# A change to a kernel

A Trainium2 kernel in raw Bass. Each change is traced through the code before it is run; then its result is given, and at the end why.

## The reference

~~~python
import numpy as np
import jax
import jax.numpy as jnp
def _softmax(x, axis=-1):
    return jax.nn.softmax(x, axis=axis)
def _gelu(x):
    return jax.nn.gelu(x, approximate=True)
def _silu(x):
    return jax.nn.silu(x)
def _sigmoid(x):
    return jax.nn.sigmoid(x)
def _layernorm(x, axis=-1, eps=1e-05):
    m = jnp.mean(x, axis=axis, keepdims=True)
    v = jnp.var(x, axis=axis, keepdims=True)
    return (x - m) / jnp.sqrt(v + eps)
def _scatter_add(tgt, idx, src, axis=0):
    return tgt.at[idx].add(src)
def _segment_sum(src, seg, n):
    return jax.ops.segment_sum(src, seg, n)
kernel_name = 'mk_cond_resid_d1_seqx_r4_7cbe75'
def setup_inputs(seed: int=0):
    np.random.seed(seed)
    _w = jnp.asarray
    def _rec_inputs():
        import jax
        import jax.numpy as jnp
        _rk = jax.random.key(seed)
        x = 7.22e-05 + 1 * jax.random.normal(jax.random.fold_in(_rk, 1), (32, 256, 256), jnp.float32)
        _lenS = 256 - jax.random.randint(jax.random.fold_in(_rk, 7), (32,), 0, max(1, 256 // 4) + 1, jnp.int32)
        _lenS2 = 256 - jax.random.randint(jax.random.fold_in(_rk, 8), (32,), 0, max(1, 256 // 4) + 1, jnp.int32)
        cond_8 = jax.random.uniform(jax.random.fold_in(_rk, 11), (32, 8), jnp.float32, 0.0, 0.999837)
        return (x, cond_8)
    x, cond_8 = _rec_inputs()
    def _L0_cond_setup():
        import jax, jax.numpy as jnp
        import numpy as np
        key = jax.random.key(seed)
        k1, k2, k3, k4, k5 = jax.random.split(key, 5)
        B, N, T, O, G = (32, 64, 256, 256, 8)
        x = jax.random.normal(k1, (B, N, T), dtype=jnp.float32)
        y = jax.random.uniform(k2, (B, G), dtype=jnp.float32)
        weight = jax.random.normal(k3, (G, O, T), dtype=jnp.float32) * (1.0 / np.sqrt(T))
        mask = jax.random.uniform(k4, (O, T), dtype=jnp.float32)
        bias = jax.random.normal(k5, (O,), dtype=jnp.float32)
        return {'x': x, 'y': y, 'weight': weight, 'mask': mask, 'bias': bias}
    _L0_cond_all = _L0_cond_setup()
    _L0_cond_in = {k: v for k, v in _L0_cond_all.items() if k in ('weight', 'mask', 'bias')}
    del _L0_cond_all
    return {'x': x, 'cond_8': cond_8, 'L0_cond_weight': _L0_cond_in['weight'], 'L0_cond_mask': _L0_cond_in['mask'], 'L0_cond_bias': _L0_cond_in['bias']}
def reference(x, cond_8, L0_cond_weight, L0_cond_mask, L0_cond_bias):
    import jax
    import jax.numpy as jnp
    def _L0_cond_ref(x, y, weight, mask, bias):
        import jax, jax.numpy as jnp
        import numpy as np
        masked_w = weight * mask[None, :, :]
        w_bot = jnp.einsum('bg,got->bot', y, masked_w)
        return jnp.einsum('bnt,bot->bno', x, w_bot) + bias
    x = x + _L0_cond_ref(x, cond_8, L0_cond_weight, L0_cond_mask, L0_cond_bias)
    return x
_drawn_inputs = setup_inputs
def setup_inputs(seed=0):
    import zlib
    import numpy as np
    out = dict(_drawn_inputs(seed))
    spreads = {}
    factors = {}
    for name, (base, spread) in spreads.items():
        noise = np.random.default_rng([zlib.crc32(name.encode()), seed]).standard_normal(out[name].shape)
        drawn = base * np.exp(spread * noise) if base else spread * noise
        out[name] = jnp.asarray(drawn.astype(out[name].dtype))
    for name, factor in factors.items():
        out[name] = (out[name] * factor).astype(out[name].dtype)
    return out
~~~

## The kernel

This version passes the check below.

~~~python
from contextlib import ExitStack
import concourse.bass as bass
from concourse import mybir
P = 128
F32 = mybir.dt.float32
F32R = mybir.dt.float32r
BF16 = mybir.dt.bfloat16
ALU = mybir.AluOpType
ACT = mybir.ActivationFunctionType
AX_X = mybir.AxisListType.X
AX_XY = mybir.AxisListType.XY
BANK = 512
TILES = 4
ROWS = P // TILES
XS = 8
OS = 4
TS = 4
WS = 4
QU = 4
WARM = 2
def conditional_residual(nc, x, cond, weight, mask, bias, out):
    B, N, T = x.shape
    G, O, _ = weight.shape
    R = P // G
    RT = R // TILES
    KC = T // P
    J = N // P
    PAIRS = B // 2
    CHUNKS = O // (R * QU)
    UNITS = CHUNKS * KC
    PAIR = 2 * J * T
    RUNS = UNITS * TILES * QU
    SPAN = O // CHUNKS
    assert O == N == T and QU * B * R == 2 * PAIR == 4 * BANK and J * O == BANK
    assert QU * T == PAIR and CHUNKS == OS == TILES == 4 and RUNS * 2 * RT == PAIR == 2 * KC * O
    assert KC == 2 and SPAN * 2 == P and QU * RT * 2 == ROWS and QU * B * RT == BANK
    x_dram = x.rearrange("(i b) (p j) t -> i p b (j t)", b=2, j=J)
    out_dram = out.rearrange("(i b) (p j) o -> i p b (j o)", b=2, j=J)
    weight_dram = weight.rearrange("g (c r q) t -> c r g (q t)", r=R, q=QU)
    mask_dram = mask.rearrange("(c r q) t -> c r (q t)", r=R, q=QU)
    with ExitStack() as ctx:
        def sb(name, shape, dt=F32):
            return ctx.enter_context(nc.sbuf_tensor(name, shape, dt))
        def psum(name, shape):
            return ctx.enter_context(nc.psum_tensor(name, shape, F32))
        def sem(name):
            return ctx.enter_context(nc.semaphore(name))
        w_raw = sb("w_raw", [P, RUNS, B, RT])
        w_hi = sb("w_hi", [P, WS, 2, KC * O], F32R)
        w_lo = sb("w_lo", [P, WS, 2, KC * O], F32R)
        weights = sb("weights", [P, CHUNKS, PAIR])
        y = sb("y", [P, B, RT])
        x_ring = sb("x_ring", [P, XS, PAIR])
        out_ring = sb("out_ring", [P, OS, PAIR])
        xt_hi = sb("xt_hi", [P, TS, KC, 2, J, P], F32R)
        xt_lo = sb("xt_lo", [P, TS, KC, 2, J, P], F32R)
        bias_rows = sb("bias_rows", [P, O])
        bias_wide = sb("bias_wide", [P, 2 * J, O])
        ident = sb("ident", [P, P])
        one_at = sb("one_at", [P, SPAN + P], BF16)
        one_of = sb("one_of", [P, QU, B, RT], BF16)
        firsts = sb("firsts", [P, ROWS])
        cond_rows = sb("cond_rows", [B, G])
        cond_wide = sb("cond_wide", [B, R, G])
        diag = sb("diag", [P, RT])
        slots = psum("slots", [P, 4, PAIR])
        def transposes(i):
            return slots[:, 2 * (i % 2) + 1, :]
        def products(i):
            return slots[:, 2 * (i % 2), :]
        yt_psum = slots[:, 3, 0:B]
        cond_loaded = sem("cond_loaded")
        bias_loaded = sem("bias_loaded")
        bias_widened = sem("bias_widened")
        ident_zeroed = sem("ident_zeroed")
        ident_ready = sem("ident_ready")
        firsts_ready = sem("firsts_ready")
        one_zeroed = sem("one_zeroed")
        one_ready = sem("one_ready")
        cond_widened = sem("cond_widened")
        yt_ready = sem("yt_ready")
        diag_ready = sem("diag_ready")
        y_ready = sem("y_ready")
        first_loaded = [sem(f"first_loaded{h}") for h in range(2)]
        chunk_loaded = [sem(f"chunk_loaded{c}") for c in range(1, CHUNKS)]
        masked_by_dve = sem("masked_by_dve")
        masked_by_pool = sem("masked_by_pool")
        unit_ready = sem("unit_ready")
        raw_by_act = sem("raw_by_act")
        raw_by_dve = sem("raw_by_dve")
        w_hi_ready = sem("w_hi_ready")
        w_lo_first = sem("w_lo_first")
        w_lo_ready = sem("w_lo_ready")
        x_loaded = [sem(f"x_loaded{s}") for s in range(XS)]
        stored = [sem(f"stored{s}") for s in range(OS)]
        transposed = sem("transposed")
        xt_hi_ready = sem("xt_hi_ready")
        xt_lo_ready = sem("xt_lo_ready")
        products_ready = sem("products_ready")
        half_ready = sem("half_ready")
        half_done = sem("half_done")
        evacuated = sem("evacuated")
        block = ctx.enter_context(nc.Block())
        HALF = PAIR // 2
        def raw_slot(u, s):
            flat = w_raw[:].rearrange("p m b r -> p (m b r)")
            return flat[:, (2 * u + s) * PAIR:(2 * u + s + 1) * PAIR]
        def parts(i):
            high, low = (w[:, i % WS].rearrange("p b (m r) -> p m b r", r=RT) for w in (w_hi, w_lo))
            return w_raw[:, :, 2 * i:2 * i + 2, :], high, low
        @block.sync
        def _(sp):
            def load_pair(i):
                sp.dma_start(x_ring[:, i % XS, :].rearrange("p (b f) -> p b f", b=2),
                             x_dram[i]).then_inc(x_loaded[i % XS], 16)
            sp.dma_start(cond_rows[:], cond).then_inc(cond_loaded, 16)
            for h in range(2):
                cols = slice(h * HALF, (h + 1) * HALF)
                sp.dma_start(weights[:, 0, cols], weight_dram[0, :, :, cols]).then_inc(first_loaded[h], 16)
            for c in range(1, CHUNKS):
                sp.dma_start(weights[:, c, :], weight_dram[c]).then_inc(chunk_loaded[c - 1], 16)
            load_pair(0)
            load_pair(1)
            sp.dma_start(bias_rows[:], bias.rearrange("(a o) -> a o", a=1).broadcast_to([P, O])).then_inc(bias_loaded, 16)
            for i in range(2, XS):
                load_pair(i)
            for i in range(XS, PAIRS):
                sp.wait_ge(transposed, i - XS + 1)
                load_pair(i)
            for s in range(OS):
                sp.wait_ge(stored[s], 16 * (PAIRS // OS + (s == OS - 1)))
        @block.gpsimd
        def _(pool):
            nc.gpsimd.memset(ident[:], 0.0).then_inc(ident_zeroed, 1)
            pool.wait_ge(ident_zeroed, 1)
            nc.gpsimd.affine_select(out=ident[:], in_=ident[:], compare_op=ALU.not_equal, fill=1.0, base=0,
                                    pattern=[[-1, P]], channel_multiplier=1).then_inc(ident_ready, 1)
            nc.gpsimd.memset(one_at[:], 0.0).then_inc(one_zeroed, 1)
            pool.wait_ge(ident_ready, 1)
            pool.wait_ge(one_zeroed, 1)
            nc.gpsimd.tensor_copy(
                one_at[:, SPAN:2 * SPAN].rearrange("p (i r q) -> p i r q", i=TILES, q=QU),
                ident[:].rearrange("p (i f) -> p i f", i=TILES)[:, :, 0:QU * RT].rearrange("p i (q r) -> p i r q", r=RT),
            ).then_inc(one_ready, 1)
            pool.wait_ge(firsts_ready, 1)
            nc.gpsimd.tensor_copy(
                one_of[:], firsts[:, 0:QU * RT].rearrange("p (q r) -> p q r", r=RT).unsqueeze(2).broadcast_to([P, QU, B, RT]),
            ).then_inc(one_ready, 1)
            pool.wait_ge(chunk_loaded[1], 32)
            nc.gpsimd.tensor_tensor(weights[:, 2, :], weights[:, 2, :], out_ring[:, 2, :],
                                    ALU.mult).then_inc(masked_by_pool, 1)
            pool.wait_ge(bias_loaded, 16)
            nc.gpsimd.tensor_copy(bias_wide[:], bias_rows[:].unsqueeze(1).broadcast_to([P, 2 * J, O])
                                  ).then_inc(bias_widened, 1)
            for i in range(1, PAIRS):
                pool.wait_ge(w_hi_ready, i + 1)
                raw, high, low = parts(i)
                nc.gpsimd.tensor_tensor(low, raw, high.bitcast(F32), ALU.subtract).then_inc(w_lo_ready, 1)
        @block.tensor
        def _(pe):
            def transpose_pair(i):
                if i < 2:
                    pe.wait_ge(raw_by_dve, UNITS - 1 + i)
                else:
                    pe.wait_ge(xt_lo_ready, i - 1)
                pe.wait_ge(x_loaded[i % XS], 16 * (i // XS + 1))
                src = x_ring[:, i % XS, :].rearrange("p (b j t) -> p b j t", b=2, j=J)
                dst = transposes(i).rearrange("p (k b j n) -> p k b j n", k=KC, b=2, j=J)
                for k in range(KC):
                    for b in range(2):
                        for j in range(J):
                            last = nc.tensor.transpose(dst[:, k, b, j, :], src[:, b, j, k * P:(k + 1) * P], ident[:])
                last.then_inc(transposed, 1)
            def weigh_unit(u):
                c, k = u // KC, u % KC
                whole = slots[:, 2 * (u % 2):2 * (u % 2) + 2, :].rearrange("p s f -> p (s f)")
                diagonal = k == c * KC // CHUNKS
                if u >= 2:
                    pe.wait_ge(raw_by_act, u - 1)
                    pe.wait_ge(raw_by_dve, u - 1)
                if k == 0:
                    if c == 0:
                        pe.wait_ge(masked_by_dve, 2)
                    elif c == 1:
                        pe.wait_ge(masked_by_dve, 3)
                    elif c == 2:
                        pe.wait_ge(masked_by_pool, 1)
                    else:
                        pe.wait_ge(masked_by_dve, 4)
                if diagonal:
                    if u == 0:
                        pe.wait_ge(one_ready, 2)
                    at = SPAN * (1 - c % 2)
                    for i in range(TILES):
                        rows = slice(i * ROWS, (i + 1) * ROWS)
                        nc.tensor.matmul(whole[:, i * BANK:(i + 1) * BANK], one_at[rows, at:at + P],
                                         one_of[rows].rearrange("p q b r -> p (q b r)"), start=True, stop=False)
                for q in range(QU):
                    for i in range(TILES):
                        rows = slice(i * ROWS, (i + 1) * ROWS)
                        at = (i * QU + q) * B * RT
                        last = nc.tensor.matmul(whole[:, at:at + B * RT],
                                                weights[rows, c, q * T + k * P:q * T + (k + 1) * P],
                                                y[rows].rearrange("p b r -> p (b r)"), start=not diagonal,
                                                stop=not diagonal or q == QU - 1)
                        if q == QU - 1 and i % 2 == 1:
                            last.then_inc(unit_ready, 1)
            def multiply_pair(i):
                pe.wait_ge(xt_lo_ready, i + 1)
                if i == 0:
                    pe.wait_ge(w_lo_first, 1)
                else:
                    pe.wait_ge(w_lo_ready, i)
                if i >= 2:
                    pe.wait_ge(evacuated, i - 1)
                for b in range(2):
                    for j in range(J):
                        dst = products(i)[:, (b * J + j) * O:(b * J + j + 1) * O]
                        for k in range(KC):
                            high, low = xt_hi[:, i % TS, k, b, j, :], xt_lo[:, i % TS, k, b, j, :]
                            wh, wl = (w[:, i % WS, b].rearrange("p (c k f) -> p k c f", k=KC, f=SPAN)[:, k]
                                      for w in (w_hi, w_lo))
                            nc.tensor.matmul(dst, high, wh, start=(k == 0), stop=False)
                            nc.tensor.matmul(dst, high, wl, start=False, stop=False)
                            last = nc.tensor.matmul(dst, low, wh, start=False, stop=(k == KC - 1))
                    if b == 0 and i == PAIRS - 1:
                        last.then_inc(half_ready, 1)
                last.then_inc(products_ready, 1)
            pe.wait_ge(ident_ready, 1)
            pe.wait_ge(cond_widened, 1)
            nc.tensor.transpose(yt_psum, cond_wide[:].rearrange("b r g -> b (r g)"),
                                ident[0:B, 0:B]).then_inc(yt_ready, 1)
            for _ in range(WARM):
                nc.tensor.matmul(slots[:, 0, 0:P], ident[:], ident[:], start=True, stop=True)
            pe.wait_ge(y_ready, 1)
            for u in range(UNITS):
                weigh_unit(u)
            transpose_pair(0)
            transpose_pair(1)
            multiply_pair(0)
            transpose_pair(2)
            transpose_pair(3)
            for i in range(1, PAIRS):
                multiply_pair(i)
                if i + 3 < PAIRS:
                    transpose_pair(i + 3)
        @block.scalar
        def _(act):
            for h in range(2):
                cols = slice(h * HALF, (h + 1) * HALF)
                act.dma_start(out_ring[:, 0, cols], mask_dram[0, :, cols].unsqueeze(1).broadcast_to([R, G, HALF])
                              ).then_inc(first_loaded[h], 16)
            for c in range(1, CHUNKS):
                act.dma_start(out_ring[:, c, :], mask_dram[c].unsqueeze(1).broadcast_to([R, G, PAIR])
                              ).then_inc(chunk_loaded[c - 1], 16)
            def high_pair(i):
                act.wait_ge(transposed, i + 1)
                if i >= TS:
                    act.wait_ge(products_ready, i - TS + 1)
                nc.scalar.copy(xt_hi[:, i % TS].rearrange("p k b j n -> p (k b j n)"),
                               transposes(i)).then_inc(xt_hi_ready, 1)
            def high_weights(i):
                if i == 0:
                    act.wait_ge(raw_by_act, UNITS)
                    act.wait_ge(raw_by_dve, UNITS)
                if i >= WS:
                    act.wait_ge(products_ready, i - WS + 1)
                raw, high, _ = parts(i)
                nc.scalar.copy(high, raw).then_inc(w_hi_ready, 1)
            def store_pair(i):
                act.wait_ge(evacuated, i + 1)
                act.dma_start(out_dram[i], out_ring[:, i % OS, :].rearrange("p (b f) -> p b f", b=2)
                              ).then_inc(stored[i % OS], 16)
            for u in range(UNITS):
                act.wait_ge(unit_ready, 2 * u + 1)
                nc.scalar.copy(raw_slot(u, 0), slots[:, 2 * (u % 2), :]).then_inc(raw_by_act, 1)
            high_pair(0)
            high_weights(0)
            high_pair(1)
            high_weights(1)
            high_weights(2)
            for i in range(PAIRS - 1):
                if i == 0:
                    high_pair(2)
                if i + 3 < PAIRS:
                    high_pair(i + 3)
                    high_weights(i + 3)
                store_pair(i)
            for b, (done, count) in enumerate(((half_done, 1), (evacuated, PAIRS))):
                act.wait_ge(done, count)
                act.dma_start(out_dram[PAIRS - 1, :, b, :], out_ring[:, OS - 1, b * J * O:(b + 1) * J * O]
                              ).then_inc(stored[OS - 1], 16)
        @block.vector
        def _(dve):
            dve.wait_ge(cond_loaded, 16)
            nc.vector.tensor_copy(cond_wide[:], cond_rows[:].unsqueeze(1).broadcast_to([B, R, G])).then_inc(cond_widened, 1)
            dve.wait_ge(ident_ready, 1)
            nc.vector.tensor_reduce(diag[:], ident[:].rearrange("p (i r g) -> p r i g", i=TILES, r=RT), axis=AX_XY,
                                    op=ALU.add).then_inc(diag_ready, 1)
            nc.vector.tensor_reduce(firsts[:], ident[:].rearrange("p (i f) -> p f i", i=TILES), axis=AX_X,
                                    op=ALU.add).then_inc(firsts_ready, 1)
            dve.wait_ge(diag_ready, 1)
            dve.wait_ge(yt_ready, 1)
            nc.vector.tensor_tensor(y[:], yt_psum.unsqueeze(2).broadcast_to([P, B, RT]),
                                    diag[:].unsqueeze(1).broadcast_to([P, B, RT]), ALU.mult).then_inc(y_ready, 1)
            for h in range(2):
                dve.wait_ge(first_loaded[h], 32)
                cols = slice(h * HALF, (h + 1) * HALF)
                nc.vector.tensor_tensor(weights[:, 0, cols], weights[:, 0, cols], out_ring[:, 0, cols],
                                        ALU.mult).then_inc(masked_by_dve, 1)
            def mask_chunk(c):
                dve.wait_ge(chunk_loaded[c - 1], 32)
                nc.vector.tensor_tensor(weights[:, c, :], weights[:, c, :], out_ring[:, c, :],
                                        ALU.mult).then_inc(masked_by_dve, 1)
            def low_pair(i):
                dve.wait_ge(xt_hi_ready, i + 1)
                high, low = (xt[:, i % TS].rearrange("p k b j n -> p (k b j n)") for xt in (xt_hi, xt_lo))
                nc.vector.tensor_tensor(low, transposes(i), high.bitcast(F32),
                                        ALU.subtract).then_inc(xt_lo_ready, 1)
            def finish(i, lo, hi, done):
                cols = slice(lo * J * O, hi * J * O)
                if i >= OS:
                    dve.wait_ge(stored[i % OS], 16 * (i // OS))
                result = out_ring[:, i % OS, cols].rearrange("p (a r q) -> p a r q", r=RT, q=QU)
                offset = bias_wide[:].rearrange("p a o -> p (a o)")[:, cols].rearrange("p (a r q) -> p a r q", r=RT, q=QU)
                nc.vector.tensor_tensor(result, products(i)[:, cols].rearrange("p (a q r) -> p a r q", r=RT, q=QU),
                                        offset, ALU.add).then_inc(done, 1)
            for u in range(UNITS):
                if u == 1:
                    mask_chunk(1)
                if u == 4:
                    mask_chunk(3)
                dve.wait_ge(unit_ready, 2 * u + 2)
                nc.vector.tensor_copy(raw_slot(u, 1), slots[:, 2 * (u % 2) + 1, :]).then_inc(raw_by_dve, 1)
            low_pair(0)
            dve.wait_ge(w_hi_ready, 1)
            raw, high, low = parts(0)
            nc.vector.tensor_tensor(low, raw, high.bitcast(F32), ALU.subtract).then_inc(w_lo_first, 1)
            low_pair(1)
            dve.wait_ge(bias_widened, 1)
            dve.wait_ge(masked_by_pool, 1)
            for i in range(PAIRS - 1):
                dve.wait_ge(products_ready, i + 1)
                finish(i, 0, 2, evacuated)
                if i == 0:
                    low_pair(2)
                if i + 3 < PAIRS:
                    low_pair(i + 3)
            dve.wait_ge(half_ready, 1)
            finish(PAIRS - 1, 0, 1, half_done)
            dve.wait_ge(products_ready, PAIRS)
            finish(PAIRS - 1, 1, 2, evacuated)
_INS = ["x", "cond_8", "L0_cond_weight", "L0_cond_mask", "L0_cond_bias"]
def kernel(**inputs):
    import numpy as np
    import concourse.bacc as bacc
    from concourse.bass_utils import run_bass_kernel_spmd
    nc = bacc.Bacc("TRN2", target_bir_lowering=False, num_devices=1)
    arrays, args = {}, []
    for name in _INS:
        a = np.ascontiguousarray(inputs[name])
        arrays[f"in_{name}"] = a
        args.append(nc.dram_tensor(f"in_{name}", a.shape, mybir.dt.from_np(a.dtype), kind="ExternalInput").ap())
    shape = inputs["x"].shape
    out = nc.dram_tensor("out", shape, F32, kind="ExternalOutput").ap()
    conditional_residual(nc, *args, out)
    result = run_bass_kernel_spmd(nc, [arrays], core_ids=[0])
    return result.results[0]["out"]
~~~

## The check

Each version is built for the chip and then run in the instruction-level simulator with its race detector on. The run must end, and the outputs must be finite and agree with the reference within bounds. A version can fail by a data race, a semaphore race, a deadlock, NaN or inf, wrong values, a read of memory that it has not written, or a refusal by the build. The simulator fills memory that was never written with NaN and refuses most reads of bytes that still belong to an earlier tile.

## Change 1, to the kernel above

~~~diff
--- before.py
+++ after.py
@@ -8,36 +8,35 @@
 ALU = mybir.AluOpType
 ACT = mybir.ActivationFunctionType
 AX_X = mybir.AxisListType.X
-AX_XY = mybir.AxisListType.XY
+B, N, T, O, G = 32, 256, 256, 256, 8
 BANK = 512
 TILES = 4
 ROWS = P // TILES
+RT = ROWS // G
+R = TILES * RT
+QU = 4
+KC = T // P
+HO = O // P
+SPAN = R * QU
+CHUNKS = O // SPAN
+UNITS = CHUNKS * KC
+PAIRS = B // 2
+PAIR = 2 * N * KC
+HALF = PAIR // 2
+BY_SPREAD = 2
 XS = 8
 OS = 4
 TS = 4
 WS = 4
-QU = 4
-WARM = 2
-def conditional_residual(nc, x, cond, weight, mask, bias, out):
-    B, N, T = x.shape
-    G, O, _ = weight.shape
-    R = P // G
-    RT = R // TILES
-    KC = T // P
-    J = N // P
-    PAIRS = B // 2
-    CHUNKS = O // (R * QU)
-    UNITS = CHUNKS * KC
-    PAIR = 2 * J * T
-    RUNS = UNITS * TILES * QU
-    SPAN = O // CHUNKS
-    assert O == N == T and QU * B * R == 2 * PAIR == 4 * BANK and J * O == BANK
-    assert QU * T == PAIR and CHUNKS == OS == TILES == 4 and RUNS * 2 * RT == PAIR == 2 * KC * O
-    assert KC == 2 and SPAN * 2 == P and QU * RT * 2 == ROWS and QU * B * RT == BANK
-    x_dram = x.rearrange("(i b) (p j) t -> i p b (j t)", b=2, j=J)
-    out_dram = out.rearrange("(i b) (p j) o -> i p b (j o)", b=2, j=J)
-    weight_dram = weight.rearrange("g (c r q) t -> c r g (q t)", r=R, q=QU)
-    mask_dram = mask.rearrange("(c r q) t -> c r (q t)", r=R, q=QU)
+SLOTS = 4
+WARM = 8
+AT_SPREAD = T
+AT_Y = AT_SPREAD + BY_SPREAD * P
+AT_BIAS = AT_Y + B * RT
+FRONT = AT_BIAS + HO
+def conditional_residual(nc, x, front, weight, mask, out):
+    assert QU * T == PAIR and O == N == T and QU * B * RT == BANK and R * BY_SPREAD == ROWS
+    assert SPAN * 2 == P and QU * RT * 2 == ROWS and KC == HO == BY_SPREAD == 2 and TILES == QU
     with ExitStack() as ctx:
         def sb(name, shape, dt=F32):
             return ctx.enter_context(nc.sbuf_tensor(name, shape, dt))
@@ -45,88 +44,85 @@
             return ctx.enter_context(nc.psum_tensor(name, shape, F32))
         def sem(name):
             return ctx.enter_context(nc.semaphore(name))
-        w_raw = sb("w_raw", [P, RUNS, B, RT])
+        w_raw = sb("w_raw", [P, KC * O, B])
         w_hi = sb("w_hi", [P, WS, 2, KC * O], F32R)
         w_lo = sb("w_lo", [P, WS, 2, KC * O], F32R)
         weights = sb("weights", [P, CHUNKS, PAIR])
-        y = sb("y", [P, B, RT])
+        first = sb("first", [P, FRONT])
         x_ring = sb("x_ring", [P, XS, PAIR])
+        x_hi = sb("x_hi", [P, TS, PAIR], F32R)
+        x_lo = sb("x_lo", [P, TS, PAIR], F32R)
         out_ring = sb("out_ring", [P, OS, PAIR])
-        xt_hi = sb("xt_hi", [P, TS, KC, 2, J, P], F32R)
-        xt_lo = sb("xt_lo", [P, TS, KC, 2, J, P], F32R)
-        bias_rows = sb("bias_rows", [P, O])
-        bias_wide = sb("bias_wide", [P, 2 * J, O])
+        zeros = sb("zeros", [P, P])
         ident = sb("ident", [P, P])
         one_at = sb("one_at", [P, SPAN + P], BF16)
-        one_of = sb("one_of", [P, QU, B, RT], BF16)
+        one_of = sb("one_of", [P, QU * RT, B], BF16)
         firsts = sb("firsts", [P, ROWS])
-        cond_rows = sb("cond_rows", [B, G])
-        cond_wide = sb("cond_wide", [B, R, G])
-        diag = sb("diag", [P, RT])
-        slots = psum("slots", [P, 4, PAIR])
-        def transposes(i):
-            return slots[:, 2 * (i % 2) + 1, :]
-        def products(i):
-            return slots[:, 2 * (i % 2), :]
-        yt_psum = slots[:, 3, 0:B]
-        cond_loaded = sem("cond_loaded")
-        bias_loaded = sem("bias_loaded")
-        bias_widened = sem("bias_widened")
+        slots = psum("slots", [P, SLOTS, PAIR])
+        masks = slots[:, 2:4, :].rearrange("p s f -> p (s f)").rearrange("p (q c t) -> p q c t", q=QU, c=BY_SPREAD)
+        y = first[:, AT_Y:AT_Y + B * RT]
+        def bias(h):
+            return first[:, AT_BIAS + h:AT_BIAS + h + 1]
+        front_loaded = sem("front_loaded")
+        zeroed = sem("zeroed")
         ident_zeroed = sem("ident_zeroed")
         ident_ready = sem("ident_ready")
         firsts_ready = sem("firsts_ready")
         one_zeroed = sem("one_zeroed")
         one_ready = sem("one_ready")
-        cond_widened = sem("cond_widened")
-        yt_ready = sem("yt_ready")
-        diag_ready = sem("diag_ready")
-        y_ready = sem("y_ready")
         first_loaded = [sem(f"first_loaded{h}") for h in range(2)]
         chunk_loaded = [sem(f"chunk_loaded{c}") for c in range(1, CHUNKS)]
+        mask_spread = sem("mask_spread")
         masked_by_dve = sem("masked_by_dve")
         masked_by_pool = sem("masked_by_pool")
         unit_ready = sem("unit_ready")
         raw_by_act = sem("raw_by_act")
         raw_by_dve = sem("raw_by_dve")
-        w_hi_ready = sem("w_hi_ready")
-        w_lo_first = sem("w_lo_first")
-        w_lo_ready = sem("w_lo_ready")
         x_loaded = [sem(f"x_loaded{s}") for s in range(XS)]
         stored = [sem(f"stored{s}") for s in range(OS)]
-        transposed = sem("transposed")
-        xt_hi_ready = sem("xt_hi_ready")
-        xt_lo_ready = sem("xt_lo_ready")
+        x_hi_first = sem("x_hi_first")
+        x_lo_first = sem("x_lo_first")
+        x_hi_ready = sem("x_hi_ready")
+        x_lo_ready = sem("x_lo_ready")
+        w_hi_ready = sem("w_hi_ready")
+        w_lo_ready = sem("w_lo_ready")
         products_ready = sem("products_ready")
-        half_ready = sem("half_ready")
-        half_done = sem("half_done")
-        evacuated = sem("evacuated")
+        evacuated = [sem(f"evacuated{h}") for h in range(HO)]
         block = ctx.enter_context(nc.Block())
-        HALF = PAIR // 2
         def raw_slot(u, s):
-            flat = w_raw[:].rearrange("p m b r -> p (m b r)")
-            return flat[:, (2 * u + s) * PAIR:(2 * u + s + 1) * PAIR]
-        def parts(i):
-            high, low = (w[:, i % WS].rearrange("p b (m r) -> p m b r", r=RT) for w in (w_hi, w_lo))
-            return w_raw[:, :, 2 * i:2 * i + 2, :], high, low
+            at = 2 * ((u % KC) * CHUNKS + u // KC) + s
+            return w_raw[:].rearrange("p m b -> p (m b)")[:, at * PAIR:(at + 1) * PAIR]
+        def raw_pair(i):
+            return w_raw[:, :, 2 * i:2 * i + 2].rearrange("p m b -> p b m")
         @block.sync
         def _(sp):
             def load_pair(i):
-                sp.dma_start(x_ring[:, i % XS, :].rearrange("p (b f) -> p b f", b=2),
-                             x_dram[i]).then_inc(x_loaded[i % XS], 16)
-            sp.dma_start(cond_rows[:], cond).then_inc(cond_loaded, 16)
-            for h in range(2):
-                cols = slice(h * HALF, (h + 1) * HALF)
-                sp.dma_start(weights[:, 0, cols], weight_dram[0, :, :, cols]).then_inc(first_loaded[h], 16)
+                sp.dma_start(x_ring[:, i % XS, :], x[i]).then_inc(x_loaded[i % XS], 16)
+            def store_half(i, h):
+                sp.wait_ge(evacuated[h], i + 1)
+                sp.dma_start(out[i, :, h * HALF:(h + 1) * HALF], out_ring[:, i % OS, h * HALF:(h + 1) * HALF]
+                             ).then_inc(stored[i % OS], 16)
+            sp.dma_start(first[:], front).then_inc(front_loaded, 16)
             for c in range(1, CHUNKS):
-                sp.dma_start(weights[:, c, :], weight_dram[c]).then_inc(chunk_loaded[c - 1], 16)
-            load_pair(0)
-            load_pair(1)
-            sp.dma_start(bias_rows[:], bias.rearrange("(a o) -> a o", a=1).broadcast_to([P, O])).then_inc(bias_loaded, 16)
-            for i in range(2, XS):
+                sp.dma_start(weights[:, c, :], weight[c]).then_inc(chunk_loaded[c - 1], 16)
+                if c >= BY_SPREAD:
+                    sp.dma_start(out_ring[:, c, :], mask[c - BY_SPREAD]).then_inc(chunk_loaded[c - 1], 16)
+            for i in range(XS):
                 load_pair(i)
-            for i in range(XS, PAIRS):
-                sp.wait_ge(transposed, i - XS + 1)
-                load_pair(i)
+            for i in range(PAIRS - 1):
+                if i + XS < PAIRS:
+                    if i == 0:
+                        sp.wait_ge(products_ready, HO)
+                    elif i == 1:
+                        sp.wait_ge(x_lo_first, 1)
+                    else:
+                        sp.wait_ge(x_lo_ready, i - 1)
+                    load_pair(i + XS)
+                sp.wait_ge(evacuated[0], i + 1)
+                sp.wait_ge(evacuated[1], i + 1)
+                sp.dma_start(out[i], out_ring[:, i % OS, :]).then_inc(stored[i % OS], 16)
+            store_half(PAIRS - 1, 0)
+            store_half(PAIRS - 1, 1)
             for s in range(OS):
                 sp.wait_ge(stored[s], 16 * (PAIRS // OS + (s == OS - 1)))
         @block.gpsimd
@@ -139,38 +135,33 @@
             pool.wait_ge(ident_ready, 1)
             pool.wait_ge(one_zeroed, 1)
             nc.gpsimd.tensor_copy(
-                one_at[:, SPAN:2 * SPAN].rearrange("p (i r q) -> p i r q", i=TILES, q=QU),
-                ident[:].rearrange("p (i f) -> p i f", i=TILES)[:, :, 0:QU * RT].rearrange("p i (q r) -> p i r q", r=RT),
+                one_at[:, SPAN:2 * SPAN].rearrange("p (i f) -> p i f", i=TILES),
+                ident[:].rearrange("p (i f) -> p i f", i=TILES)[:, :, 0:QU * RT],
             ).then_inc(one_ready, 1)
             pool.wait_ge(firsts_ready, 1)
             nc.gpsimd.tensor_copy(
-                one_of[:], firsts[:, 0:QU * RT].rearrange("p (q r) -> p q r", r=RT).unsqueeze(2).broadcast_to([P, QU, B, RT]),
+                one_of[:], firsts[:, 0:QU * RT].unsqueeze(2).broadcast_to([P, QU * RT, B]),
             ).then_inc(one_ready, 1)
-            pool.wait_ge(chunk_loaded[1], 32)
-            nc.gpsimd.tensor_tensor(weights[:, 2, :], weights[:, 2, :], out_ring[:, 2, :],
-                                    ALU.mult).then_inc(masked_by_pool, 1)
-            pool.wait_ge(bias_loaded, 16)
-            nc.gpsimd.tensor_copy(bias_wide[:], bias_rows[:].unsqueeze(1).broadcast_to([P, 2 * J, O])
-                                  ).then_inc(bias_widened, 1)
-            for i in range(1, PAIRS):
-                pool.wait_ge(w_hi_ready, i + 1)
-                raw, high, low = parts(i)
-                nc.gpsimd.tensor_tensor(low, raw, high.bitcast(F32), ALU.subtract).then_inc(w_lo_ready, 1)
+            for c in range(BY_SPREAD, CHUNKS):
+                pool.wait_ge(chunk_loaded[c - 1], 32)
+                nc.gpsimd.tensor_tensor(weights[:, c, :], weights[:, c, :], out_ring[:, c, :],
+                                        ALU.mult).then_inc(masked_by_pool, 1)
+            pool.wait_ge(x_loaded[1], 16)
+            nc.gpsimd.tensor_copy(x_hi[:, 1, :], x_ring[:, 1, :]).then_inc(x_hi_first, 1)
+            pool.wait_ge(x_hi_first, 1)
+            nc.gpsimd.tensor_tensor(x_lo[:, 1, :], x_ring[:, 1, :], x_hi[:, 1, :].bitcast(F32),
+                                    ALU.subtract).then_inc(x_lo_first, 1)
         @block.tensor
         def _(pe):
-            def transpose_pair(i):
-                if i < 2:
-                    pe.wait_ge(raw_by_dve, UNITS - 1 + i)
-                else:
-                    pe.wait_ge(xt_lo_ready, i - 1)
-                pe.wait_ge(x_loaded[i % XS], 16 * (i // XS + 1))
-                src = x_ring[:, i % XS, :].rearrange("p (b j t) -> p b j t", b=2, j=J)
-                dst = transposes(i).rearrange("p (k b j n) -> p k b j n", k=KC, b=2, j=J)
-                for k in range(KC):
-                    for b in range(2):
-                        for j in range(J):
-                            last = nc.tensor.transpose(dst[:, k, b, j, :], src[:, b, j, k * P:(k + 1) * P], ident[:])
-                last.then_inc(transposed, 1)
+            def spread_masks():
+                pe.wait_ge(front_loaded, 16)
+                for c in range(BY_SPREAD):
+                    for i in range(TILES):
+                        rows = slice(i * ROWS, (i + 1) * ROWS)
+                        last = nc.tensor.matmul(masks[:, i, c, :],
+                                                first[rows, AT_SPREAD + c * P:AT_SPREAD + (c + 1) * P],
+                                                first[rows, 0:T], start=True, stop=True)
+                last.then_inc(mask_spread, 1)
             def weigh_unit(u):
                 c, k = u // KC, u % KC
                 whole = slots[:, 2 * (u % 2):2 * (u % 2) + 2, :].rearrange("p s f -> p (s f)")
@@ -178,15 +169,10 @@
                 if u >= 2:
                     pe.wait_ge(raw_by_act, u - 1)
                     pe.wait_ge(raw_by_dve, u - 1)
-                if k == 0:
-                    if c == 0:
-                        pe.wait_ge(masked_by_dve, 2)
-                    elif c == 1:
-                        pe.wait_ge(masked_by_dve, 3)
-                    elif c == 2:
-                        pe.wait_ge(masked_by_pool, 1)
-                    else:
-                        pe.wait_ge(masked_by_dve, 4)
+                if u == 1 or u == 2:
+                    pe.wait_ge(masked_by_dve, 3)
+                if c >= BY_SPREAD and k == 0:
+                    pe.wait_ge(masked_by_pool, c - BY_SPREAD + 1)
                 if diagonal:
                     if u == 0:
                         pe.wait_ge(one_ready, 2)
@@ -194,175 +180,162 @@
                     for i in range(TILES):
                         rows = slice(i * ROWS, (i + 1) * ROWS)
                         nc.tensor.matmul(whole[:, i * BANK:(i + 1) * BANK], one_at[rows, at:at + P],
-                                         one_of[rows].rearrange("p q b r -> p (q b r)"), start=True, stop=False)
+                                         one_of[rows].rearrange("p m b -> p (m b)"), start=True, stop=False)
                 for q in range(QU):
+                    if u == 0 and q % 2 == 0:
+                        pe.wait_ge(masked_by_dve, q // 2 + 1)
                     for i in range(TILES):
                         rows = slice(i * ROWS, (i + 1) * ROWS)
                         at = (i * QU + q) * B * RT
                         last = nc.tensor.matmul(whole[:, at:at + B * RT],
                                                 weights[rows, c, q * T + k * P:q * T + (k + 1) * P],
-                                                y[rows].rearrange("p b r -> p (b r)"), start=not diagonal,
-                                                stop=not diagonal or q == QU - 1)
+                                                y[rows], start=not diagonal, stop=not diagonal or q == QU - 1)
                         if q == QU - 1 and i % 2 == 1:
                             last.then_inc(unit_ready, 1)
             def multiply_pair(i):
-                pe.wait_ge(xt_lo_ready, i + 1)
-                if i == 0:
-                    pe.wait_ge(w_lo_first, 1)
+                if i >= SLOTS:
+                    pe.wait_ge(evacuated[0], i - SLOTS + 1)
+                    pe.wait_ge(evacuated[1], i - SLOTS + 1)
+                if i == 1:
+                    pe.wait_ge(x_lo_first, 1)
                 else:
-                    pe.wait_ge(w_lo_ready, i)
-                if i >= 2:
-                    pe.wait_ge(evacuated, i - 1)
-                for b in range(2):
-                    for j in range(J):
-                        dst = products(i)[:, (b * J + j) * O:(b * J + j + 1) * O]
+                    pe.wait_ge(x_lo_ready, i - 1)
+                pe.wait_ge(w_lo_ready, i)
+                for h in range(HO):
+                    for b in range(2):
+                        dst = slots[:, i % SLOTS, h * HALF + b * N:h * HALF + (b + 1) * N]
                         for k in range(KC):
-                            high, low = xt_hi[:, i % TS, k, b, j, :], xt_lo[:, i % TS, k, b, j, :]
-                            wh, wl = (w[:, i % WS, b].rearrange("p (c k f) -> p k c f", k=KC, f=SPAN)[:, k]
-                                      for w in (w_hi, w_lo))
-                            nc.tensor.matmul(dst, high, wh, start=(k == 0), stop=False)
-                            nc.tensor.matmul(dst, high, wl, start=False, stop=False)
-                            last = nc.tensor.matmul(dst, low, wh, start=False, stop=(k == KC - 1))
-                    if b == 0 and i == PAIRS - 1:
-                        last.then_inc(half_ready, 1)
-                last.then_inc(products_ready, 1)
-            pe.wait_ge(ident_ready, 1)
-            pe.wait_ge(cond_widened, 1)
-            nc.tensor.transpose(yt_psum, cond_wide[:].rearrange("b r g -> b (r g)"),
-                                ident[0:B, 0:B]).then_inc(yt_ready, 1)
+                            wh, wl = (w[:, i % WS, b, k * O + h * P:k * O + (h + 1) * P] for w in (w_hi, w_lo))
+                            xh, xl = (v[:, i % TS, (k * 2 + b) * N:(k * 2 + b + 1) * N] for v in (x_hi, x_lo))
+                            nc.tensor.matmul(dst, wh, xh, start=(k == 0), stop=False)
+                            nc.tensor.matmul(dst, wh, xl, start=False, stop=False)
+                            last = nc.tensor.matmul(dst, wl, xh, start=False, stop=(k == KC - 1))
+                    last.then_inc(products_ready, 1)
+            pe.wait_ge(zeroed, 1)
             for _ in range(WARM):
-                nc.tensor.matmul(slots[:, 0, 0:P], ident[:], ident[:], start=True, stop=True)
-            pe.wait_ge(y_ready, 1)
+                nc.tensor.matmul(slots[:, 0, 0:P], zeros[:], zeros[:], start=True, stop=True)
+            spread_masks()
             for u in range(UNITS):
                 weigh_unit(u)
-            transpose_pair(0)
-            transpose_pair(1)
-            multiply_pair(0)
-            transpose_pair(2)
-            transpose_pair(3)
+            pe.wait_ge(raw_by_act, UNITS)
+            pe.wait_ge(raw_by_dve, UNITS)
+            pe.wait_ge(x_loaded[0], 16)
+            for h in range(HO):
+                for b in range(2):
+                    for k in range(KC):
+                        last = nc.tensor.matmul(slots[:, 0, h * HALF + b * N:h * HALF + (b + 1) * N],
+                                                w_raw[:, k * O + h * P:k * O + (h + 1) * P, b],
+                                                x_ring[:, 0, (k * 2 + b) * N:(k * 2 + b + 1) * N],
+                                                start=(k == 0), stop=(k == KC - 1))
+                last.then_inc(products_ready, 1)
             for i in range(1, PAIRS):
                 multiply_pair(i)
-                if i + 3 < PAIRS:
-                    transpose_pair(i + 3)
         @block.scalar
         def _(act):
             for h in range(2):
                 cols = slice(h * HALF, (h + 1) * HALF)
-                act.dma_start(out_ring[:, 0, cols], mask_dram[0, :, cols].unsqueeze(1).broadcast_to([R, G, HALF])
-                              ).then_inc(first_loaded[h], 16)
-            for c in range(1, CHUNKS):
-                act.dma_start(out_ring[:, c, :], mask_dram[c].unsqueeze(1).broadcast_to([R, G, PAIR])
-                              ).then_inc(chunk_loaded[c - 1], 16)
-            def high_pair(i):
-                act.wait_ge(transposed, i + 1)
+                act.dma_start(weights[:, 0, cols], weight[0, :, cols]).then_inc(first_loaded[h], 16)
+            def high_x(i):
+                act.wait_ge(x_loaded[i % XS], 16 * (i // XS + 1))
                 if i >= TS:
-                    act.wait_ge(products_ready, i - TS + 1)
-                nc.scalar.copy(xt_hi[:, i % TS].rearrange("p k b j n -> p (k b j n)"),
-                               transposes(i)).then_inc(xt_hi_ready, 1)
+                    act.wait_ge(products_ready, HO * (i - TS + 1))
+                nc.scalar.copy(x_hi[:, i % TS, :], x_ring[:, i % XS, :]).then_inc(x_hi_ready, 1)
             def high_weights(i):
-                if i == 0:
+                if i == 1:
                     act.wait_ge(raw_by_act, UNITS)
                     act.wait_ge(raw_by_dve, UNITS)
                 if i >= WS:
-                    act.wait_ge(products_ready, i - WS + 1)
-                raw, high, _ = parts(i)
-                nc.scalar.copy(high, raw).then_inc(w_hi_ready, 1)
-            def store_pair(i):
-                act.wait_ge(evacuated, i + 1)
-                act.dma_start(out_dram[i], out_ring[:, i % OS, :].rearrange("p (b f) -> p b f", b=2)
-                              ).then_inc(stored[i % OS], 16)
+                    act.wait_ge(products_ready, HO * (i - WS + 1))
+                nc.scalar.copy(w_hi[:, i % WS], raw_pair(i)).then_inc(w_hi_ready, 1)
+            def finish(i):
+                act.wait_ge(products_ready, HO * i + 1)
+                if i >= OS:
+                    act.wait_ge(stored[i % OS], 16 * (i // OS))
+                nc.scalar.activation(out_ring[:, i % OS, 0:HALF], slots[:, i % SLOTS, 0:HALF], ACT.Identity,
+                                     bias=bias(0)).then_inc(evacuated[0], 1)
             for u in range(UNITS):
                 act.wait_ge(unit_ready, 2 * u + 1)
                 nc.scalar.copy(raw_slot(u, 0), slots[:, 2 * (u % 2), :]).then_inc(raw_by_act, 1)
-            high_pair(0)
-            high_weights(0)
-            high_pair(1)
             high_weights(1)
+            high_x(2)
             high_weights(2)
-            for i in range(PAIRS - 1):
-                if i == 0:
-                    high_pair(2)
+            act.wait_ge(front_loaded, 16)
+            for i in range(PAIRS):
+                finish(i)
                 if i + 3 < PAIRS:
-                    high_pair(i + 3)
+                    high_x(i + 3)
                     high_weights(i + 3)
-                store_pair(i)
-            for b, (done, count) in enumerate(((half_done, 1), (evacuated, PAIRS))):
-                act.wait_ge(done, count)
-                act.dma_start(out_dram[PAIRS - 1, :, b, :], out_ring[:, OS - 1, b * J * O:(b + 1) * J * O]
-                              ).then_inc(stored[OS - 1], 16)
         @block.vector
         def _(dve):
-            dve.wait_ge(cond_loaded, 16)
-            nc.vector.tensor_copy(cond_wide[:], cond_rows[:].unsqueeze(1).broadcast_to([B, R, G])).then_inc(cond_widened, 1)
+            nc.vector.memset(zeros[:], 0.0).then_inc(zeroed, 1)
             dve.wait_ge(ident_ready, 1)
-            nc.vector.tensor_reduce(diag[:], ident[:].rearrange("p (i r g) -> p r i g", i=TILES, r=RT), axis=AX_XY,
-                                    op=ALU.add).then_inc(diag_ready, 1)
             nc.vector.tensor_reduce(firsts[:], ident[:].rearrange("p (i f) -> p f i", i=TILES), axis=AX_X,
                                     op=ALU.add).then_inc(firsts_ready, 1)
-            dve.wait_ge(diag_ready, 1)
-            dve.wait_ge(yt_ready, 1)
-            nc.vector.tensor_tensor(y[:], yt_psum.unsqueeze(2).broadcast_to([P, B, RT]),
-                                    diag[:].unsqueeze(1).broadcast_to([P, B, RT]), ALU.mult).then_inc(y_ready, 1)
+            dve.wait_ge(mask_spread, 1)
             for h in range(2):
-                dve.wait_ge(first_loaded[h], 32)
-                cols = slice(h * HALF, (h + 1) * HALF)
-                nc.vector.tensor_tensor(weights[:, 0, cols], weights[:, 0, cols], out_ring[:, 0, cols],
-                                        ALU.mult).then_inc(masked_by_dve, 1)
-            def mask_chunk(c):
-                dve.wait_ge(chunk_loaded[c - 1], 32)
-                nc.vector.tensor_tensor(weights[:, c, :], weights[:, c, :], out_ring[:, c, :],
-                                        ALU.mult).then_inc(masked_by_dve, 1)
-            def low_pair(i):
-                dve.wait_ge(xt_hi_ready, i + 1)
-                high, low = (xt[:, i % TS].rearrange("p k b j n -> p (k b j n)") for xt in (xt_hi, xt_lo))
-                nc.vector.tensor_tensor(low, transposes(i), high.bitcast(F32),
-                                        ALU.subtract).then_inc(xt_lo_ready, 1)
-            def finish(i, lo, hi, done):
-                cols = slice(lo * J * O, hi * J * O)
+                dve.wait_ge(first_loaded[h], 16)
+                cols = weights[:, 0, h * HALF:(h + 1) * HALF].rearrange("p (q t) -> p q t", t=T)
+                nc.vector.tensor_tensor(cols, cols, masks[:, 2 * h:2 * h + 2, 0, :], ALU.mult).then_inc(masked_by_dve, 1)
+            dve.wait_ge(chunk_loaded[0], 16)
+            cols = weights[:, 1, :].rearrange("p (q t) -> p q t", t=T)
+            nc.vector.tensor_tensor(cols, cols, masks[:, :, 1, :], ALU.mult).then_inc(masked_by_dve, 1)
+            def low_x(i):
+                dve.wait_ge(x_hi_ready, i - 1)
+                nc.vector.tensor_tensor(x_lo[:, i % TS, :], x_ring[:, i % XS, :], x_hi[:, i % TS, :].bitcast(F32),
+                                        ALU.subtract).then_inc(x_lo_ready, 1)
+            def low_weights(i):
+                dve.wait_ge(w_hi_ready, i)
+                nc.vector.tensor_tensor(w_lo[:, i % WS], raw_pair(i), w_hi[:, i % WS].bitcast(F32),
+                                        ALU.subtract).then_inc(w_lo_ready, 1)
+            def finish(i):
+                dve.wait_ge(products_ready, HO * (i + 1))
                 if i >= OS:
                     dve.wait_ge(stored[i % OS], 16 * (i // OS))
-                result = out_ring[:, i % OS, cols].rearrange("p (a r q) -> p a r q", r=RT, q=QU)
-                offset = bias_wide[:].rearrange("p a o -> p (a o)")[:, cols].rearrange("p (a r q) -> p a r q", r=RT, q=QU)
-                nc.vector.tensor_tensor(result, products(i)[:, cols].rearrange("p (a q r) -> p a r q", r=RT, q=QU),
-                                        offset, ALU.add).then_inc(done, 1)
+                nc.vector.tensor_scalar(out_ring[:, i % OS, HALF:PAIR], slots[:, i % SLOTS, HALF:PAIR], bias(1), None,
+                                        ALU.add).then_inc(evacuated[1], 1)
             for u in range(UNITS):
-                if u == 1:
-                    mask_chunk(1)
-                if u == 4:
-                    mask_chunk(3)
                 dve.wait_ge(unit_ready, 2 * u + 2)
                 nc.vector.tensor_copy(raw_slot(u, 1), slots[:, 2 * (u % 2) + 1, :]).then_inc(raw_by_dve, 1)
-            low_pair(0)
-            dve.wait_ge(w_hi_ready, 1)
-            raw, high, low = parts(0)
-            nc.vector.tensor_tensor(low, raw, high.bitcast(F32), ALU.subtract).then_inc(w_lo_first, 1)
-            low_pair(1)
-            dve.wait_ge(bias_widened, 1)
-            dve.wait_ge(masked_by_pool, 1)
-            for i in range(PAIRS - 1):
-                dve.wait_ge(products_ready, i + 1)
-                finish(i, 0, 2, evacuated)
-                if i == 0:
-                    low_pair(2)
+            low_weights(1)
+            low_x(2)
+            low_weights(2)
+            dve.wait_ge(front_loaded, 16)
+            for i in range(PAIRS):
+                finish(i)
                 if i + 3 < PAIRS:
-                    low_pair(i + 3)
-            dve.wait_ge(half_ready, 1)
-            finish(PAIRS - 1, 0, 1, half_done)
-            dve.wait_ge(products_ready, PAIRS)
-            finish(PAIRS - 1, 1, 2, evacuated)
-_INS = ["x", "cond_8", "L0_cond_weight", "L0_cond_mask", "L0_cond_bias"]
+                    low_x(i + 3)
+                    low_weights(i + 3)
 def kernel(**inputs):
     import numpy as np
     import concourse.bacc as bacc
     from concourse.bass_utils import run_bass_kernel_spmd
+    x, cond, weight, mask, bias = (np.asarray(inputs[name]) for name in (
+        "x", "cond_8", "L0_cond_weight", "L0_cond_mask", "L0_cond_bias"))
+    x_in = x.reshape(PAIRS, 2, N, KC, P).transpose(0, 4, 3, 1, 2).reshape(PAIRS, P, PAIR)
+    weight_in = weight.reshape(G, CHUNKS, TILES, QU, RT, T).transpose(1, 2, 4, 0, 3, 5).reshape(CHUNKS, P, PAIR)
+    rows = mask.reshape(CHUNKS, TILES, QU, RT, T)
+    mask_in = np.broadcast_to(rows[BY_SPREAD:].transpose(0, 1, 3, 2, 4)[:, :, :, None],
+                              (CHUNKS - BY_SPREAD, TILES, RT, G, QU, T)).reshape(CHUNKS - BY_SPREAD, P, PAIR)
+    front = np.zeros((P, FRONT), np.float32)
+    front[:, 0:T] = rows[:BY_SPREAD].transpose(2, 0, 1, 3, 4).reshape(P, T)
+    spread = front[:, AT_SPREAD:AT_Y].reshape(TILES, BY_SPREAD, R, BY_SPREAD, R, G)
+    for c in range(BY_SPREAD):
+        for r in range(R):
+            spread[:, c, r, c, r, :] = 1.0
+    front[:, AT_SPREAD:AT_Y] = spread.reshape(P, BY_SPREAD * P)
+    y = np.zeros((TILES, RT, G, RT, B), np.float32)
+    for r in range(RT):
+        y[:, r, :, r, :] = cond.T
+    front[:, AT_Y:AT_BIAS] = y.reshape(P, B * RT)
+    front[:, AT_BIAS:FRONT] = bias.reshape(HO, P).T
     nc = bacc.Bacc("TRN2", target_bir_lowering=False, num_devices=1)
     arrays, args = {}, []
-    for name in _INS:
-        a = np.ascontiguousarray(inputs[name])
+    for name, a in (("x", x_in), ("front", front), ("weight", weight_in), ("mask", mask_in)):
+        a = np.ascontiguousarray(a)
         arrays[f"in_{name}"] = a
         args.append(nc.dram_tensor(f"in_{name}", a.shape, mybir.dt.from_np(a.dtype), kind="ExternalInput").ap())
-    shape = inputs["x"].shape
-    out = nc.dram_tensor("out", shape, F32, kind="ExternalOutput").ap()
+    out = nc.dram_tensor("out", (PAIRS, P, PAIR), F32, kind="ExternalOutput").ap()
     conditional_residual(nc, *args, out)
     result = run_bass_kernel_spmd(nc, [arrays], core_ids=[0])
-    return result.results[0]["out"]
+    got = np.asarray(result.results[0]["out"]).reshape(PAIRS, P, HO, 2, N)
+    return np.ascontiguousarray(got.transpose(0, 3, 4, 2, 1).reshape(B, N, O))
~~~

### Trace

1. Hunks in order.
- Constants: shapes fixed; RT=4, R=16, SPAN=64, CHUNKS=4, UNITS=8, PAIR=1024, HALF=512; `first` columns: masks 0:256, spread 256:512, y 512:640, bias 640:642.
- Buffers: `w_raw` [P,512,32], new `first`, `x_hi`, `x_lo`, `zeros`; `masks` is PSUM slots 2 and 3 (banks 4-7); new semaphores; `raw_slot`, `raw_pair`.
- SP: loads, and now the stores.
- Pool: masks chunks 2, 3; splits x pair 1.
- PE: `spread_masks`, new waits in `weigh_unit`, weights now stationary, pair 0 in plain fp32.
- ACT and DVE: `high_x`, `low_x`, `finish` split by half.
- Host: layouts.

2. SBUF per partition: w_raw 64 KiB, w_hi and w_lo 32, weights 16, x_ring 32, x_hi and x_lo 32, out_ring 16, first 2.5, the rest about 2.5. About 197 KiB, under 208; x_hi/x_lo replace xt_hi/xt_lo at equal size.

3. `spread_masks`. `masks[:, i, c, :]` has flat offset i*512 + c*256, so bank 4+i. Row tile i writes bank 4+i only, so two row tiles never share a bank. Both matmuls into a bank have start=True, stop=True; the second clears bits, and the Trainium skill, "PSUM — Partial Sum Buffer", states that only bits are cleared and data stays readable. Values: front partition is (q, c, i', r); spread picks, in tile q, row (c, r16) onto output partition (r16, g). So `masks[(i',r,g), q, c, t]` is mask row c*64+i'*16+q*4+r, which matches `weight_in` partition (i,r,g), column (q,t).

4. PSUM reuse around `masks`. Unit 0 writes slots 0, 1 while DVE reads banks 4-7: different banks. Unit 1 writes slots 2, 3 after `masked_by_dve >= 3`, the last read of `masks`. Unit 0 waits for 1 at q=0 (columns 0:512) and 2 at q=2. Unit 2 needs chunk 1: count 3. Chunks 2, 3 wait on `masked_by_pool` 1, 2. `chunk_loaded[0]` gets one DMA (16), the others two (32), as waited. PE's read of y follows its `front_loaded` wait.

5. Layout of w_raw. Unit (c,k) column at = (i*4+q)*128 + r*32 + b, since y is (r,b). Slot index 2*(k*4+c)+s, so m = k*256 + c*64 + i*16 + q*4 + r = k*O + o. The diagonal: `one_at[i*32+f, 64+i*16+f] = 1` for f<16; `one_of[i*32+f, m, b] = (m==f)`; with at = 64*(1-c%2) the one falls on t = (c%2)*64+i*16+f of half k=c//2, which is t=o. The residual holds. Output partition is o%128, columns (h,b,n); the host undoes that; bias(h) is bias[h*128+p].

6. Product counts. `products_ready` rises 2 per pair. ACT finish(i) waits 2i+1 and reads the bank of h=0 while PE writes the h=1 bank of the slot; DVE waits 2i+2 and reads the other bank. In one bank b=0 stops before b=1 starts. Pair 0 waits for both raw counts at 8 before slot 0 is written, which also frees slots 1-3. Pair 4 waits `evacuated` 1 on both. `x_lo_ready`: low_x(2) gives 1, low_x(i) gives i-1; w_lo_ready: low_weights(i) gives i. `high_x(5)` overwrites x_hi slot 1 after products_ready 4, pair 1 done, itself after `x_lo_first`. low_x(i) inherits that through `x_hi_ready`. DVE's read of `raw_pair` follows w_hi_ready, after raw counts 8.

7. x_ring reuse. Pair 8 into slot 0 waits products_ready 2: PE is the only reader of slot 0. Pair 9 waits `x_lo_first`. Pair i+8 waits x_lo_ready i-1, which is low_x(i), after high_x(i). Each reader is covered.

8. out_ring slots 2, 3 hold masks first. finish(2) on ACT waits products_ready 5; PE waited `masked_by_pool` 1 at unit 4 and 2 at unit 6, before all products. The removed `dve.wait_ge(masked_by_pool, 1)` is replaced by that chain.

9. Deadlock? SP trip i: load wait, evacuated i+1, store i. finish(i) needs store i-4, issued on trip i-4. high_x(i+3) after finish(i) needs load i+3, for i+3>=8 issued on trip i-5, needing low_x(i-5), long done. For i=5: pair 8, trip 0, needs products_ready 2. No cycle. Trip 2 needs low_x(2), early.

10. `stored` counts. Slot s receives pairs s, s+4, s+8, s+12: 64 for s=0..2; slot 3 has three whole stores and two halves, 80. The final waits agree. Can a wait be met by mixed increments? finish(i) waits 16*(i//4); the next store on that semaphore is store i, which needs evacuated[0] and [1] at i+1, after both waits. For pair 15, `store_half(15, 0)` waits only `evacuated[0] >= 16`, and adds to stored[3], from 48 to 64. DVE's finish(15) waits `stored[3] >= 48`. Is the half store ordered after DVE's wait? It follows ACT's finish(15), which itself waited stored[3] >= 48, so store 11 had landed in full before the half store issued; the value 48 is reached only by stores 3, 7, 11. But nothing orders the increment to 64 after DVE's wait: ACT needs only products_ready 31, DVE waits for 32. In the passing code DVE did both halves, so its wait preceded the increment. The Trainium skill, "DMA: Bandwidth & Descriptors", warns of two DMAs in flight on one semaphore; here they are never in flight together, so the wait for 48 is sound in data terms. Whether the detector accepts it is not shown.

11. Similar pattern on `x_loaded`: x_loaded[0] waited by PE at 16, reload after products. x_loaded[1] by Pool, reload after x_lo_first. x_loaded[s] by ACT, reload after low_x. All ordered.

12. Legality. Pool `tensor_copy(x_hi[:, 1, :], x_ring[:, 1, :])` writes F32R from GpSimd; the passing code has Pool write F32R by tensor_tensor, a different instruction; the Trainium skill does not say whether the copy is allowed or rounds. The Pool read after it waits `x_hi_first`. The pair 0 matmul takes an fp32 stationary with step 32 elements; "TensorE: Matmul & The Clock Gate" limits the step for fast weight load, which fp32 does not use. F32R stationary [128,128], moving [128,256]. DVE multiplies take one PSUM input. ACT Identity with a [P,1] bias in SBUF; DVE tensor_scalar with a pointer scalar at partition 0. `raw_pair` is a three-dim strided pattern. Warm matmuls read `zeros` after `zeroed`.

13. Neighbours on Pool: the two mask multiplies touch different chunks; the `one_of` copy waits firsts_ready. On DVE the reduce into `firsts` waits ident_ready.

14. Weighing. No certain fault appears. The open risks are the `stored[3]` increment unordered with DVE's wait (step 10) and a build refusal of the Pool F32R copy or strided stationary. The riskiest new access is unit 1 overwriting `masks`, closed by `pe.wait_ge(masked_by_dve, 3)`. The forecast is a pass.

Verdict before the run: it passes the check (chance of passing: 66 in 100).

### Result

The version passed the check. It also gave the right result on a Trainium2 chip.

## Why change 1 passed

A near version failed with a data race:

~~~text
PsumBankConflict: PSUM bank conflict (core 0): PE WRITE(slots) and the earlier PE WRITE(slots) both use PSUM bank 6, partitions 0-31, and nothing orders them: the earlier instruction is PE instruction #10 and engine PE is only synchronized with PE instructions through #0. PSUM collision: two Tensor Engine matmuls from different row tiles (stationary operands at SBUF partitions 32 and 0, tiling mode 32x128) write the same PSUM bank quadrant (partitions 0-127 and 0-127) without ordering. The PE array runs different row tiles of one tiling mode concurrently; on trn2 this is NRT error 1004 (PSUM_COLLISION) at 4 or more fp32 columns per matmul and silently wrong sums at 1-2 columns.
[cut]
~~~

From that version to this one (the hunks that bear on the fault; 3 others are left out):

~~~diff
--- before.py
+++ after.py
@@ -60,4 +60,5 @@
         firsts = sb("firsts", [P, ROWS])
         slots = psum("slots", [P, SLOTS, PAIR])
+        masks = slots[:, 2:4, :].rearrange("p s f -> p (s f)").rearrange("p (q c t) -> p q c t", q=QU, c=BY_SPREAD)
         y = first[:, AT_Y:AT_Y + B * RT]
         def bias(h):
@@ -155,9 +156,8 @@
             def spread_masks():
                 pe.wait_ge(front_loaded, 16)
-                for n in range(BY_SPREAD):
+                for c in range(BY_SPREAD):
                     for i in range(TILES):
-                        c = (i + n) % BY_SPREAD
                         rows = slice(i * ROWS, (i + 1) * ROWS)
-                        last = nc.tensor.matmul(slots[:, 2 + c, i * T:(i + 1) * T],
+                        last = nc.tensor.matmul(masks[:, i, c, :],
                                                 first[rows, AT_SPREAD + c * P:AT_SPREAD + (c + 1) * P],
                                                 first[rows, 0:T], start=True, stop=True)
~~~

The weakest place was the new `spread_masks`, where four row tiles, with stationary operands at partitions 0, 32, 64 and 96, each write all 128 PSUM partitions. The Trainium skill, "PSUM — Partial Sum Buffer", states that different row tiles may not use one bank at the same time, and the message says the same.

The `masks` view, rearranged `p (q c t) -> p q c t`, keeps this right. `masks[:, i, c, :]` starts at i*512 + c*256 inside slots 2 and 3, so tile i writes bank 4+i only.

The near version wrote `slots[:, 2 + c, i * T:(i + 1) * T]` with `c = (i + n) % BY_SPREAD`, which is bank 4 + 2c + i//2. Trip n=0 gives banks 4, 6, 5, 7; trip n=1 gives 6, 4, 7, 5. Tile 1 writes bank 6 on n=0 and tile 0 writes it on n=1 with no wait between. Those are the only two writes of bank 6 in `spread_masks`, and they match the message: bank 6, operands at partitions 32 and 0. If that version also ran eight warm matmuls, tile 1's falls near #10.

`weigh_unit` also keeps tile i in bank i of `whole`, as the earlier kernel did. Unit 1 reuses banks 4 to 7 after `pe.wait_ge(masked_by_dve, 3)`.

The trace in hindsight. The forecast was right. Step 3 decided it: "Row tile i writes bank 4+i only". Step 4 closed the reuse of those banks.

Step 9 is false in "high_x(i+3) ... needing low_x(i-5)" for i=5 and 6 only: trip 0 waits `products_ready` 2 and trip 1 waits `x_lo_first`; no low_x(0) or low_x(1) exists. The step gave trip 0 correctly itself.

Step 10 is false in "In the passing code DVE did both halves, so its wait preceded the increment". That holds for the first half only: the second call, `finish(PAIRS - 1, 1, 2, evacuated)`, also waits `stored[3]` at 48, and nothing orders the first half store's increment to 64 after that wait. The passing code therefore already had the unordered increment that the step describes, but at a wait for 48 that DVE had already passed once, in the first half. Its "never in flight together" holds for store 11 and the half stores, but the two half stores of pair 15 can be in flight together; only the final wait for 80 follows them.

Step 10 left the detector's handling of `stored[3]` open, and step 14 left the Pool F32R copy and the strided fp32 stationary open. The check accepted all three, and the chip run gave the right result; one run does not test every schedule.

To carry over. When a change adds matmuls whose operands start at partitions 0, 32, 64 and 96, compute the PSUM bank of every output over all loop trips. Check that no bank quadrant is written by two row tiles of one tiling mode without a wait or an explicit drain between them.
